# A change to a kernel

A Trainium2 kernel in raw Bass. Each change is traced through the code before it is run; then its result is given, and at the end why.

## The kernel

This version passes the check below. Parts that the changes do not touch are left out, as marked.

~~~python
from contextlib import ExitStack
import concourse.bass as bass
from concourse import mybir
ALU = mybir.AluOpType
ACT = mybir.ActivationFunctionType
AX_X = mybir.AxisListType.X
F32 = mybir.dt.float32
BF16 = mybir.dt.bfloat16
I32 = mybir.dt.int32
P = 128
EPS = 1e-5
TOP_K = 2
def xattn_moe_kernel(nc, x, ctx_in, wq, bq, wo, bo, gate_wt, gate_b, w1, b1, w3, b3, w2, b2,
                     sw1, sb1, sw3, sb3, sw2, sb2, out):
    B, S, D = x.shape
    T = B * S
    NT = T // P
    TB = S // P
    DK = 16
    H = D // DK
    GH = 4
    NG = H // GH
    KC = D // P
    E, _, F = w1.shape
    FC = -(-F // P)
    FL = F - (FC - 1) * P
    MAX_BLOCKS = (T * TOP_K + E * (P - 1)) // P
    assert S == 512 and D == 256 and H == 16 and FL % 32 == 0 and FL < P
    SCALE = float(DK) ** -0.5
# ... lines 30 to 37 stand in the diff
        def sb(name, shape, dt=F32):
            return stack.enter_context(nc.sbuf_tensor(name, shape, dt))
        def sem(name):
            return stack.enter_context(nc.semaphore(name))
        xres = sb("xres", [P, NT, D])
        xn = sb("xn", [P, NT, D])
# ... lines 44 to 47 left out
        ident = sb("ident", [P, P])
        ident_b = sb("ident_b", [P, P], BF16)
        stats = sb("stats", [P, TB, 6])
        mv = sb("mv", [P, TB, 2])
        var = sb("var", [P, TB])
        lnv = sb("lnv", [P, TB])
        y0 = sb("y0", [P, TB])
        newt = sb("newt", [P, TB])
        rstd = sb("rstd", [P, TB])
# ... lines 57 to 65 left out
        sb13_sb = sb("sb13_sb", [P, FC, 2])
        gw_sb = sb("gw_sb", [P, KC, E])
        gb_sb = sb("gb_sb", [P, E])
        W13_N, W2_N, B13_N = E * KC * 2 * F, E * FC * D, E * 2 * F
        QK_N, V_N, PR_N, VG_N = NG * GH * S // 2, NT * D, 8 * S, 2 * TB * GH * 32
        arena = sb("arena", [P, max(W13_N + W2_N + B13_N, 2 * QK_N + V_N + PR_N + VG_N)])
# ... lines 72 to 78 stand in the diff
        v_grp = arena[:, o:o + VG_N].rearrange("p (r j h d) -> p r j h d", r=2, j=TB, h=GH)
        w13_sb = arena[:, 0:W13_N].rearrange("p (e k f) -> p e k f", e=E, k=KC)
        w2_sb = arena[:, W13_N:W13_N + W2_N].rearrange("p (e c d) -> p e c d", e=E, c=FC)
        b13_sb = arena[:, W13_N + W2_N:W13_N + W2_N + B13_N].rearrange("p (e f) -> p e f", e=E)
        PB = [("cst", 2 * TB * D), ("xT", KC * S), ("cT", KC * S), ("kf", KC * S), ("qf", KC * S),
              ("qparts", 3 * KC * S // 2), ("kparts", 3 * KC * S // 2)]
        FB = [("x2T", KC * T), ("lgT", S), ("sa", 2 * S), ("sz", 2 * S), ("shT", FC * S)]
# ... lines 86 to 89 left out
        def carve(parts):
            at, got = 0, {}
# ... lines 92 to 103 left out
        x2T = fb["x2T"].rearrange("p (k t) -> p k t", k=KC)
        lgT = fb["lgT"]
        sh_a = fb["sa"].rearrange("p (r s) -> p r s", r=2)
        sh_z = fb["sz"].rearrange("p (r s) -> p r s", r=2)
        sh_hT = fb["shT"].rearrange("p (c s) -> p c s", c=FC)
# ... lines 109 to 143 left out
        ps = stack.enter_context(nc.psum_tensor("ps", [P, 8, 512], F32))
# ... lines 145 to 151 left out
        s_ew = sem("s_ew")
        s_x = [sem(f"s_x{b}") for b in range(B)]
        s_c = [sem(f"s_c{r}") for r in range(2)]
# ... lines 155 to 160 stand in the diff
        s_cTp = sem("s_cTp")
        s_xTp = sem("s_xTp")
        s_cT = sem("s_cT")
# ... lines 164 to 172 left out
        s_kd = sem("s_kd")
        s_qd = sem("s_qd")
        s_st = [sem(f"s_st{g}") for g in range(NG)]
        s_mrow = [sem(f"s_mrow{g}") for g in range(NG)]
        s_ones = sem("s_ones")
        s_rp = sem("s_rp")
        s_rc = sem("s_rc")
# ... lines 180 to 182 left out
        s_exp = sem("s_exp")
        s_pv = sem("s_pv")
        s_pvc = sem("s_pvc")
        s_vg = sem("s_vg")
        s_norm = sem("s_norm")
        s_gTp = sem("s_gTp")
        s_gT = sem("s_gT")
        s_gp = sem("s_gp")
        s_ge = sem("s_ge")
        s_glp = sem("s_glp")
        s_gl = sem("s_gl")
# ... lines 194 to 200 left out
        s_a1 = sem("s_a1")
        s_z1 = sem("s_z1")
        s_h1 = sem("s_h1")
        s_dn1 = sem("s_dn1")
        s_y1 = sem("s_y1")
# ... lines 206 to 220 left out
        def loop(eng, lo, hi, body):
            with eng.Fori(lo, hi) as i:
                body(i)
        def pairs(eng, n, body):
# ... lines 225 to 230 stand in the diff
        def ring_base(b):
            return PRE + PER + (PER + TB) * (b - 1) if not isinstance(b, int) or b else PRE
        def step_units(g, with_wo, with_s1, with_m):
            units = []
            for t in range(TB):
                if t == 1 and with_m:
                    units.append(("m", 0))
                if with_s1:
# ... lines 239 to 245 left out
        def batch_units(b):
            at, offs = 0, []
# ... lines 248 to 251 left out
        def bank_of(b, k):
            return (ring_base(b if isinstance(b, int) and b == 0 else 1) + k) % 3
        RING_END = ring_base(B - 1) + batch_units(B - 1)[1]
        block = stack.enter_context(nc.Block())
        @block.sync
        def _(sp):
            sp.dma_start(wq_sb[:, :, :], wq.rearrange("(k p) e -> p k e", p=P)).then_inc(s_wq, 16)
            sp.dma_start(bq_sb[:, :], bq.rearrange("(k p) -> p k", p=P)).then_inc(s_bq, 16)
            sp.wait_ge(s_const, 3)
            def load(b, r, n):
# ... lines 262 to 269 stand in the diff
                if b < 2:
                    load(b, b, 0)
                sp.dma_start(xres[:, TB * b:TB * b + TB, :], x_v[b]).then_inc(s_x[b], 16)
            for g in range(NG):
                for j in range(GH):
                    h = GH * g + j
                    sp.dma_start(wo_sb[32 * j:32 * j + DK, g, :], wo[DK * h:DK * h + DK, :]).then_inc(s_wo, 16)
            sp.dma_start(wo_sb[DK:DK + 1, 0, :], bo.rearrange("(a d) -> a d", a=1)).then_inc(s_wo, 16)
# ... lines 278 to 280 left out
            sp.dma_start(sw2_sb[0:FL, FC - 1, :], sw2[(FC - 1) * P:F, :]).then_inc(s_sw, 16)
            sp.dma_start(sw2_sb[FL:FL + 1, FC - 1, :], sb2.rearrange("(a d) -> a d", a=1)).then_inc(s_sw, 16)
            for n, bias in enumerate((sb1, sb3)):
                sp.dma_start(sb13_sb[:, 0:FC - 1, n], bias[0:(FC - 1) * P].rearrange("(c p) -> p c", p=P)).then_inc(s_sw, 16)
                sp.dma_start(sb13_sb[0:FL, FC - 1, n:n + 1], bias[(FC - 1) * P:F].rearrange("(p a) -> p a", a=1)).then_inc(s_sw, 16)
            sp.dma_start(gw_sb[:, :, :], gate_wt.rearrange("(k p) e -> p k e", p=P)).then_inc(s_sw, 16)
            sp.dma_start(gb_sb[:, :], gate_b.rearrange("(a e) -> a e", a=1).to_broadcast([P, E])).then_inc(s_sw, 16)
            sp.dma_start(xs_dram.rearrange("(n p) d -> p n d", p=P),
                         zrow[:, :].rearrange("p (a d) -> p a d", a=1).to_broadcast([P, MAX_BLOCKS, D])).then_inc(s_zero, 16)
# ... lines 290 to 317 stand in the diff
                _, _, _ = kinds(b, 0)
                last = isinstance(b, int) and b == B - 1
                for g in range(NG):
# ... lines 321 to 330 left out
            sp.wait_ge(s_vg, NG * B)
# ... lines 332 to 335 left out
            sp.dma_start(w2_sb[0:FL, :, FC - 1, :], w2[:, (FC - 1) * P:F, :].rearrange("e p d -> p e d")).then_inc(s_ew, 16)
            sp.dma_start(w2_sb[FL:FL + 1, :, FC - 1, :], b2.rearrange("(a e) d -> a e d", a=1)).then_inc(s_ew, 16)
            for n, bias in enumerate((b1, b3)):
                sp.dma_start(b13_sb[:, :, n * F:n * F + F],
                             bias.rearrange("(a e) f -> a e f", a=1).to_broadcast([P, E, F])).then_inc(s_ew, 16)
            sp.wait_ge(s_scat, 16 * TOP_K * NT)
# ... lines 342 to 359 left out
            for j in range(NT):
                sp.wait_ge(s_fin, j + 1)
                sp.dma_start(out_v[j], xres[:, j, :]).then_inc(s_out, 16)
            sp.wait_ge(s_out, 16 * NT)
        @block.gpsimd
        def _(pool):
            chain = [0]
            def link(ins):
                chain[0] += 1
                ins.then_inc(s_pool, 1)
                pool.wait_ge(s_pool, chain[0])
# ... lines 371 to 382 left out
            pool.iota(iota_e[:, :], [[1, E]], base=-E, channel_multiplier=0,
                      allow_small_or_imprecise_dtypes=True).then_inc(s_const, 1)
            pool.iota(iota_n[:, :], [[1, MAX_BLOCKS]], base=0, channel_multiplier=0,
                      allow_small_or_imprecise_dtypes=True).then_inc(s_const, 1)
            pool.iota(iota_c[:, :], [[P, NT]], base=0, channel_multiplier=0,
                      allow_small_or_imprecise_dtypes=True).then_inc(s_const, 1)
            link(pool.memset(tB[:, :, :], 0.0))
            pool.memset(tB[:, :, DK:DK + 1], 1.0).then_inc(s_const, 1)
# ... lines 391 to 397 stand in the diff
                pool.wait_ge(s_vp, 2 * b + 4)
                pool.tensor_tensor(kf[:, :, :], kf[:, :, :], kparts[:, 0, :, :], ALU.subtract).then_inc(s_pool, 1)
                pool.wait_ge(s_pool, 6 + 3 * b)
# ... lines 401 to 404 left out
                split(b)
            def v_group(b, g):
                i = NG * b + g
# ... lines 408 to 414 stand in the diff
            pool.wait_ge(s_route, 1)
            pool.wait_ge(s_zero, 16)
            for j in range(NT):
                for k in range(TOP_K):
                    pool.indirect_dma_start(
                        out=xs_dram, out_offset=bass.IndirectOffsetOnAxis(ap=slot[:, k, j:j + 1], axis=0),
# ... lines 421 to 423 left out
            for j in range(NT):
                if j >= 4:
                    pool.wait_ge(s_fin, j - 3)
                for k in range(TOP_K):
                    pool.indirect_dma_start(
                        out=gath[:, j % 4, k, :], out_offset=None, in_=os_dram,
                        in_offset=bass.IndirectOffsetOnAxis(ap=slot[:, k, j:j + 1], axis=0)).then_inc(s_g[j % 4], 16)
        @block.scalar
        def _(act):
            for s, n in ((s_cT, 2), (s_xT, 2), (s_kf, 2), (s_qf, 2), (s_exp, 2), (s_gT, 2), (s_ge, 1),
                         (s_xbe, 1), (s_h, 2), (s_hT, 1)):
                act.sem_inc(s, n)
            act.wait_ge(s_bq, 16)
            act.activation(bqs_sb[:, :], bq_sb[:, :], ACT.Copy, scale=SCALE).then_inc(s_act, 1)
            def rstd_guess(n):
                act.wait_ge(s_var, n + 1)
# ... lines 440 to 446 stand in the diff
                    act.wait_ge(s_cTp, 2 * b + c + 1)
                    act.activation(cT[:, c, :], ps[:, 2 + c, :], ACT.Copy).then_inc(s_cT, 1)
                act.wait_ge(s_qp, 2 * b + 2)
                for c in range(KC):
                    act.wait_ge(s_xTp, 2 * b + c + 1)
                    act.activation(xT[:, c, :], ps[:, c, :], ACT.Copy).then_inc(s_xT, 1)
# ... lines 453 to 463 left out
            loop(act, 0, B, evac)
            def exps(i):
                for t in range(TB):
                    act.wait_ge(s_pv, TB * i + t + 1)
                    for q in range(2):
                        act.wait_ge(s_s2, 2 * TB * i + 2 * t + q + 1)
                        r = 4 * (t % 2) + 2 * q
# ... lines 471 to 486 stand in the diff
                def first(c):
                    n = FC * b + c
                    rows = P if c < FC - 1 else FL
                    act.wait_ge(s_up1, n + 1)
                    act.activation(sh_a[0:rows, c % 2, :], ps[0:rows, 2 * (c % 2), :], ACT.Identity,
                                   bias=sb13_sb[0:rows, c, 0:1]).then_inc(s_a1, 1)
                def silu(c):
                    n = FC * b + c
                    rows = P if c < FC - 1 else FL
                    act.wait_ge(s_z1, n + 1)
                    if c == 0:
                        act.wait_ge(s_dn1, 4 * b + 4)
                    act.activation(sh_hT[0:rows, c, :], sh_z[0:rows, c % 2, :], ACT.Silu).then_inc(s_h1, 1)
                first(0)
                first(1)
                silu(0)
                first(2)
                silu(1)
                silu(2)
            loop(act, 0, B, shared)
            def x_evac(n, par):
                act.wait_ge(s_xbp, n + 3)
                act.wait_ge(s_up, n + 1)
                act.activation(xbT[:, par, :, :], ps[:, 0, 0:D].rearrange("p (k s) -> p k s", k=KC),
                               ACT.Copy).then_inc(s_xbe, 1)
# ... lines 512 to 515 left out
            def h_evac(n, par):
# ... lines 517 to 520 left out
                act.activation(e_hT[0:FL, par, FC - 1, :], ps[0:FL, 5, (FC - 1) * P:FC * P], ACT.Copy).then_inc(s_hT, 1)
# ... lines 522 to 532 left out
                h_evac(n, n % 2)
        @block.vector
# ... lines 535 to 586 stand in the diff
                dve.wait_ge(s_dve, c0 + 2)
                dve.tensor_copy(qparts[:, 1, :, :], qf[:, :, :]).then_inc(s_dve, 1)
                dve.wait_ge(s_dve, c0 + 3)
                dve.tensor_tensor(qparts[:, 2, :, :], qf[:, :, :], qparts[:, 1, :, :], ALU.subtract).then_inc(s_qs, 1)
            loop(dve, 0, B, project)
            at[0] += 3 * B
            STEP = GH * TB + 1 + 3
            A0 = at[0]
            def scores_tile(n, bank, u, par):
                dve.wait_ge(s_rp, n + 1)
                dve.tensor_reduce(nmax[:, par, u:u + 1], ps[:, BR + bank, :], AX_X, ALU.max, negate=True).then_inc(s_rc, 1)
            def max_parts(n, par, last_unit, c0):
                dve.wait_ge(s_rc, 3 + last_unit + 1)
                dve.wait_ge(s_rp, last_unit + 1)
                dve.tensor_copy(mparts[:, 0, :], nmax[:, par, :]).then_inc(s_dve, 1)
                dve.wait_ge(s_dve, c0 + 1)
                dve.tensor_tensor(mparts[:, 1, :], nmax[:, par, :], mparts[:, 0, :], ALU.subtract).then_inc(s_mp, 1)
            def max_rows(n, bank, after):
                dve.wait_ge(s_rp, n + 1)
# ... lines 606 to 622 stand in the diff
            dve.wait_ge(s_const, 11)
            for n in range(2):
                for u in range(GH * TB):
                    k = n * (GH * TB + 1) + u
                    scores_tile(k, k % 3, u, n)
                if n == 0:
                    max_parts(0, 0, GH * TB - 1, A0)
                    m_unit = GH * TB
                    max_rows(m_unit, m_unit % 3, lambda: None)
                    dve.wait_ge(s_mT, 1)
                    dve.sem_inc(s_rc, 1)
            max_parts(1, 1, PRE - 1, A0 + 1)
            A1 = A0 + 2
            def steps(b):
                offs, total = batch_units(b)
                rb = ring_base(b)
                for g in range(NG):
                    i = NG * b + g
                    with_wo, with_s1, with_m = kinds(b, g)
# ... lines 642 to 666 stand in the diff
            steps(0)
            loop(dve, 1, B - 1, steps)
            steps(B - 1)
            normalise(NG * B - 1, NG - 1, A1 + 3 * (NG * B) - 4)
            for j in range(TB):
# ... lines 672 to 688 stand in the diff
                dve.wait_ge(s_dve, c[0])
            def over_e(v):
                return v.rearrange("p (j a) -> p j a", a=1).to_broadcast([P, NT, E])
            def over_j(v):
                return v.rearrange("p (a e) -> p a e", a=1).to_broadcast([P, NT, E])
# ... lines 694 to 700 left out
            for k in range(TOP_K):
                link(dve.reduce_max(rt1[:, :], bia[:, :, :], axis=AX_X))
                link(dve.tensor_tensor(cand[:, :, :], bia[:, :, :], over_e(rt1[:, :]), ALU.is_equal))
                link(dve.tensor_tensor(cand[:, :, :], cand[:, :, :], over_j(iota_e[:, :]), ALU.mult))
                link(dve.tensor_reduce(rt2[:, :], cand[:, :, :], AX_X, ALU.min))
                link(dve.tensor_tensor(oneh[:, k, :, :], over_j(iota_e[:, :]), over_e(rt2[:, :]), ALU.is_equal))
                link(dve.tensor_tensor(cand[:, :, :], sco[:, :, :], oneh[:, k, :, :], ALU.mult))
                link(dve.reduce_sum(rw[:, k, :], cand[:, :, :], axis=AX_X))
                if k + 1 < TOP_K:
# ... lines 710 to 715 stand in the diff
            link(dve.memset(cum[:, 0, :], 0.0))
            for j in range(NT):
                link(dve.tensor_tensor(cum[:, j + 1, :], whole[:, j, :], cum[:, j, :], ALU.add))
            link(dve.tensor_tensor(cmpc[:, :, :],
                                   cum[:, NT, :].rearrange("p (e a) -> p e a", a=1).to_broadcast([P, E, NT]),
                                   iota_c[:, :].rearrange("p (a n) -> p a n", a=1).to_broadcast([P, E, NT]), ALU.is_gt))
# ... lines 722 to 733 left out
            link(dve.tensor_tensor(cand[:, :, :], before, cum[:, 0:NT, :], ALU.add))
            link(dve.tensor_tensor(cand[:, :, :], cand[:, :, :], over_j(off[:, :]), ALU.add))
            for k in range(TOP_K):
# ... lines 737 to 761 stand in the diff
            dve.wait_ge(s_ew, 16 * (3 * E + 4))
            def blocks(n, par):
                ex = dve.value_load(blk[0:1, bass.ds(n, 1)], min_val=0, max_val=E - 1)
                dve.wait_ge(s_up, n + 3)
                dve.tensor_tensor(e_a[:, :], ps[:, 1 + 2 * par, 0:F], b13_sb[:, ex, 0:F], ALU.add).then_inc(s_dve, 1)
                dve.tensor_tensor(e_c[:, :], ps[:, 2 + 2 * par, 0:F], b13_sb[:, ex, F:2 * F], ALU.add).then_inc(s_upc, 1)
                dve.wait_ge(s_dve, A3 + 1 + n)
                dve.wait_ge(s_upc, n + 3)
                dve.wait_ge(s_h, n + 1)
                dve.tensor_tensor(e_z[:, par, :], e_a[:, :], e_c[:, :], ALU.mult).then_inc(s_z, 1)
# ... lines 772 to 786 left out
            for j in range(NT):
                dve.wait_ge(s_g[j % 4], 32 * (j // 4) + 32)
                dve.scalar_tensor_tensor(xres[:, j, :], gath[:, j % 4, 0, :], rw[:, 0, j:j + 1], xres[:, j, :],
                                         ALU.mult, ALU.add).then_inc(s_dve, 1)
                dve.wait_ge(s_dve, A4 + j + 1)
                dve.scalar_tensor_tensor(xres[:, j, :], gath[:, j % 4, 1, :], rw[:, 1, j:j + 1], xres[:, j, :],
                                         ALU.mult, ALU.add).then_inc(s_fin, 1)
        @block.tensor
        def _(pe):
            for s, n in ((s_kp, 2), (s_qp, 2), (s_vp, 2), (s_pv, 2), (s_glp, 1), (s_dn1, 4), (s_xbp, 2),
                         (s_up, 2), (s_hp, 2), (s_o, 2)):
                pe.sem_inc(s, n)
            pe.wait_ge(s_const, 11)
            pe.wait_ge(s_wq, 16)
            def project(b, par, r):
# ... lines 802 to 807 left out
                pe.wait_ge(s_xn, b + 1)
                pe.wait_ge(s_xT, 2 * b + 2)
                for c in range(KC):
                    for j in range(TB):
                        ins = pe.transpose(ps[:, c, P * j:P * j + P], xn_tile(b, j, c), ident[:, :])
                    ins.then_inc(s_xTp, 1)
# ... lines 814 to 834 left out
            def xn_tile(b, j, c):
                return xn[:, TB * b + j, P * c:P * c + P]
# ... lines 837 to 839 left out
            pe.wait_ge(s_qf, 2 + 2 * B)
            pe.wait_ge(s_ones, 3)
# ... lines 842 to 848 stand in the diff
                pe.wait_ge(s_mp, i + 1)
                pe.transpose(ps[0:2 * GH * TB, BR + bank, 0:P // 2].bitcast(BF16),
                             mparts[:, :, :].rearrange("p a b -> p (a b)"), ident_b[:, :]).then_inc(s_rp, 1)
            def out_projection(n, bank, j):
                pe.wait_ge(s_rc, n + 1)
                for g in range(NG):
                    ins = pe.matmul(ps[:, BR + bank, 0:D], aT[:, g, P * j:P * j + P], wo_sb[:, g, :],
                                    start=(g == 0), stop=(g == NG - 1))
                ins.then_inc(s_rp, 1)
            def weighted_sum(i, g, t):
                pe.wait_ge(s_exp, 2 + 2 * TB * i + 2 * t + 2)
                if t == 0:
                    pe.wait_ge(s_pvc, i + 1)
                    pe.wait_ge(s_vg, i + 1)
                for j in range(GH):
                    ins = pe.matmul(ps[32 * j:32 * j + 32, BPV, :], v_grp[:, g % 2, t, j, :],
# ... lines 865 to 871 stand in the diff
                if n == 0:
                    maxima(GH * TB, (GH * TB) % 3, 0)
            def steps(b):
                offs, total = batch_units(b)
                rb = ring_base(b)
                for g in range(NG):
                    i = NG * b + g
                    with_wo, with_s1, with_m = kinds(b, g)
                    k = offs[g]
# ... lines 881 to 893 stand in the diff
                            k += 1
                        if with_s1:
                            for c in range(TB):
                                scores_for_max(rb + k, bank_of(b, k), (g + 2) % NG, t * TB + c)
# ... lines 898 to 902 left out
                    if g == 0 and with_wo:
                        pe.wait_ge(s_norm, NG * b)
                        for j in range(TB):
                            out_projection(rb + k, bank_of(b, k), j)
                            k += 1
            pe.wait_ge(s_wo, 16 * (H + 1))
            steps(0)
# ... lines 910 to 939 stand in the diff
                sel = selb[:, :, :].rearrange("p j e -> p (j e)")
                pe.matmul(ps[:, 4, 0:NT * E], tri[:, :], sel, start=True, stop=True)
                pe.matmul(ps[:, 4, NT * E:2 * NT * E], ones_b[:, :], sel, start=True, stop=True).then_inc(s_cnt, 1)
            def shared(b):
                def up(c):
                    n = FC * b + c
                    rows = P if c < FC - 1 else FL
                    if not (isinstance(b, int) and b == 0 and c < 2):
                        pe.wait_ge(s_z1, n - 1)
                    for half in range(2):
# ... lines 950 to 956 stand in the diff
                pe.wait_ge(s_h1, FC * b + FC)
                pe.wait_ge(s_y1, 2 * b + 1)
                for j in range(TB):
                    for c in range(FC):
                        rows = P if c < FC - 1 else FL + 1
# ... lines 962 to 972 stand in the diff
                pe.wait_ge(s_xbe, n + 1)
                for k in range(KC):
                    ins = pe.transpose(ps[:, 0, P * k:P * k + P], xb[:, par, P * k:P * k + P], ident[:, :])
# ... lines 976 to 978 left out
                for half in range(2):
# ... lines 980 to 983 left out
            def down(n, par):
# ... lines 985 to 987 left out
                for c in range(FC):
                    rows = P if c < FC - 1 else FL
# ... lines 990 to 993 left out
                for c in range(FC):
                    rows = P if c < FC - 1 else FL + 1
# ... lines 996 to 1011 left out
def kernel(**inputs):
    import numpy as _np
# ... lines 1014 to 1017 left out
    arrays, args = {}, []
    for name in _NAMES:
# ... lines 1020 to 1025 stand in the diff
    shape = inputs["x"].shape
    out = nc.dram_tensor("out_x", shape, _mybir.dt.float32, kind="ExternalOutput").ap()
    xattn_moe_kernel(nc, *args, out)
    r = _run(nc, [arrays], core_ids=[0])
    return r.results[0]["out_x"]
~~~

## The check

Each version is built for the chip and then run in the instruction-level simulator with its race detector on. The run must end, and the outputs must be finite and agree with the reference within bounds. A version can fail by a data race, a semaphore race, a deadlock, NaN or inf, wrong values, a read of memory that it has not written, or a refusal by the build. The simulator fills memory that was never written with NaN and refuses most reads of bytes that still belong to an earlier tile.

## Change 1, to the kernel above

~~~diff
--- before.py
+++ after.py
@@ -30,8 +30,8 @@
     x_v = x.rearrange("b (j p) d -> b p j d", p=P)
     ctx_v = ctx_in.rearrange("b (j p) d -> b p j d", p=P)
     out_v = out.rearrange("b (j p) d -> (b j) p d", p=P)
-    q_dram = nc.dram_tensor("q_parts", (B, NG, 3, DK, GH, S), BF16).ap()
-    k_dram = nc.dram_tensor("k_parts", (B, NG, 3, DK, GH, S), BF16).ap()
+    q_dram = nc.dram_tensor("q_parts", (B, 3 * NG, DK, GH * S), BF16).ap()
+    k_dram = nc.dram_tensor("k_parts", (B, 3 * NG, DK, GH * S), BF16).ap()
     xs_dram = nc.dram_tensor("slot_rows", (MAX_BLOCKS * P, D), F32).ap()
     os_dram = nc.dram_tensor("slot_results", (MAX_BLOCKS * P, D), F32).ap()
     with ExitStack() as stack:
@@ -72,7 +72,7 @@
         q_st = arena[:, 0:QK_N].bitcast(BF16).rearrange("p (g h s) -> p g h s", g=NG, h=GH)
         k_st = arena[:, QK_N:2 * QK_N].bitcast(BF16).rearrange("p (g h s) -> p g h s", g=NG, h=GH)
         o = 2 * QK_N
-        v_all = arena[:, o:o + V_N].rearrange("p (j h d) -> p j h d", j=NT, h=H)
+        v_all = arena[:, o:o + V_N].rearrange("p (j g d h) -> p j g d h", j=NT, g=NG, h=GH)
         o += V_N
         probs = arena[:, o:o + PR_N].rearrange("p (r s) -> p r s", r=8)
         o += PR_N
@@ -155,6 +155,7 @@
         s_dve = sem("s_dve")
         s_act = sem("s_act")
         s_pool = sem("s_pool")
+        s_ln = sem("s_ln")
         s_var = sem("s_var")
         s_y0 = sem("s_y0")
         s_xn = sem("s_xn")
@@ -225,6 +226,7 @@
             with eng.Fori(0, n // 2) as r:
                 for par in range(2):
                     body(2 * r + par, par, r)
+        SR = 7 * DK
         PRE = 2 * GH * TB + 1
         PER = NG * (GH * TB + 1)
         BR, BS2, BPV = 0, 3, 7
@@ -262,8 +264,8 @@
                 if n:
                     sp.wait_ge(s_cTp, 2 * (b - 1))
                 sp.dma_start(cst[:, r, :, :], ctx_v[b]).then_inc(s_c[r], 16)
-            sp.sem_inc(s_kd, 16 * 12)
-            sp.sem_inc(s_qd, 16 * 12)
+            sp.sem_inc(s_kd, 16)
+            sp.sem_inc(s_qd, 16)
             for r in range(2):
                 sp.sem_inc(s_os[r], 16)
             for b in range(B):
@@ -290,28 +292,35 @@
             def parts_out(b, par, r):
                 for ready, parts, dram, s in ((s_ks, kparts, k_dram, s_kd), (s_qs, qparts, q_dram, s_qd)):
                     sp.wait_ge(ready, b + 2)
-                    for part in range(3):
-                        for c in range(KC):
-                            for gg in range(2):
-                                sp.dma_start(dram[b, 2 * c + gg, part].rearrange("d h s -> h d s"),
-                                             parts[64 * gg:64 * gg + 64, part, c, :]).then_inc(s, 16)
+                    sp.dma_start(dram[b].rearrange("(n g) d (h s) -> (g d h) n s", g=NG // KC, s=S),
+                                 parts.rearrange("p t k s -> p (t k) s")).then_inc(s, 16)
+            def stacks(b, g):
+                qd, kd = (dram[b].rearrange("(t g) d s -> g t d s", g=NG)[g] for dram in (q_dram, k_dram))
+                for part in range(2):
+                    rows = slice(3 * DK * part, 3 * DK * (part + 1))
+                    sp.dma_start(q_st[rows, g, :, :].rearrange("p h s -> p (h s)"),
+                                 qd[part:part + 1].to_broadcast([3, DK, GH * S])).then_inc(s_st[g], 16)
+                    sp.dma_start(k_st[rows, g, :, :].rearrange("p h s -> p (h s)"), kd).then_inc(s_st[g], 16)
+                rows = slice(6 * DK, 7 * DK)
+                sp.dma_start(q_st[rows, g, :, :].rearrange("p h s -> p (h s)"), qd[2]).then_inc(s_st[g], 16)
+                sp.dma_start(k_st[rows, g, :, :].rearrange("p h s -> p (h s)"), kd[0]).then_inc(s_st[g], 16)
             parts_out(0, 0, 0)
-            for b in range(2, B):
-                load(b, b % 2, 1)
-                parts_out(b - 1, 0, 0)
-            parts_out(B - 1, 0, 0)
-            def stacks(b, g):
-                for dst, dram, rows in ((q_st, q_dram, (0, 0, 0, 1, 1, 2)), (k_st, k_dram, (0, 1, 2, 0, 1, 0))):
-                    for n, part in enumerate(rows):
-                        sp.dma_start(dst[DK * n:DK * n + DK, g, :, :], dram[b, g, part]).then_inc(s_st[g], 16)
-            sp.wait_ge(s_kd, 16 * 12 * (B + 1))
-            sp.wait_ge(s_qd, 16 * 12 * (B + 1))
+            load(2, 0, 1)
+            sp.wait_ge(s_ones, 3)
+            sp.wait_ge(s_kd, 32)
+            sp.wait_ge(s_qd, 32)
             for g in range(NG):
                 stacks(0, g)
+            for b in range(1, B):
+                parts_out(b, 0, 0)
+                if b + 2 < B:
+                    load(b + 2, b % 2, 1)
+            sp.wait_ge(s_kd, 16 * (B + 1))
+            sp.wait_ge(s_qd, 16 * (B + 1))
             def mrow(b, g, n):
                 sp.wait_ge(s_mT, n + 1)
                 for part in range(2):
-                    sp.dma_start(q_st[96 + part:97 + part, g, :, :],
+                    sp.dma_start(q_st[SR + part:SR + part + 1, g, :, :],
                                  mT[GH * TB * part:GH * TB * (part + 1), :]).then_inc(s_mrow[g], 16)
             mrow(0, 0, 0)
             def steps(b):
@@ -391,7 +400,7 @@
             pool.sem_inc(s_ks, 1)
             def split(b):
                 pool.wait_ge(s_kf, 2 * b + 4)
-                pool.wait_ge(s_kd, 16 * 12 * (b + 1))
+                pool.wait_ge(s_kd, 16 * (b + 1))
                 pool.wait_ge(s_pool, 4 + 3 * b)
                 pool.tensor_copy(kparts[:, 0, :, :], kf[:, :, :]).then_inc(s_pool, 1)
                 pool.wait_ge(s_pool, 5 + 3 * b)
@@ -408,7 +417,7 @@
                 if i >= 2:
                     pool.wait_ge(s_pv, TB * (i - 1) + 2)
                 pool.tensor_copy(v_grp[:, g % 2, :, :, 0:DK],
-                                 v_all[:, TB * b:TB * b + TB, GH * g:GH * g + GH, :]).then_inc(s_vg, 1)
+                                 v_all[:, TB * b:TB * b + TB, g, :, :].rearrange("p j d h -> p j h d")).then_inc(s_vg, 1)
             pool.wait_ge(s_v, 2 + 2 * B)
             for i in range(NG * B):
                 v_group(i // NG, i % NG)
@@ -440,7 +449,8 @@
                 act.activation(lnv[:, :], var[:, :], ACT.Ln).then_inc(s_act, 1)
                 act.wait_ge(s_act, n + 2)
                 act.activation(y0[:, :], lnv[:, :], ACT.Exp, scale=-0.5).then_inc(s_y0, 1)
-            loop(act, 0, B, rstd_guess)
+            for n in range(B):
+                rstd_guess(n)
             def evac(b):
                 act.wait_ge(s_kp, 2 * b + 2)
                 for c in range(KC):
@@ -471,16 +481,24 @@
                         act.activation(probs[:, r:r + 2, :], ps[:, BS2 + 2 * q:BS2 + 2 * q + 2, :],
                                        ACT.Exp).then_inc(s_exp, 1)
             act.wait_ge(s_v, 2 + 2 * B)
-            loop(act, 0, NG * B, exps)
-            loop(act, B, 2 * B, rstd_guess)
+            for i in range(NG):
+                exps(i)
+            def exps_and_guess(b):
+                for g in range(NG):
+                    exps(NG * b + g)
+                    if g == 1:
+                        rstd_guess(B - 1 + b)
+            loop(act, 1, B, exps_and_guess)
             def g_evac(b):
                 for c in range(KC):
                     act.wait_ge(s_gTp, 2 * b + c + 1)
-                    act.activation(x2T[:, c, bass.ds(S * b, S)], ps[:, c, :], ACT.Copy).then_inc(s_gT, 1)
+                    act.activation(x2T[:, c, bass.ds(S * b, S)], ps[:, 3 + c, :], ACT.Copy).then_inc(s_gT, 1)
                 act.wait_ge(s_gp, b + 1)
                 act.wait_ge(s_glp, b + 1)
-                act.activation(lgT[0:E, :], ps[0:E, 2, :], ACT.Copy).then_inc(s_ge, 1)
-            loop(act, 0, B, g_evac)
+                act.activation(lgT[0:E, :], ps[0:E, 5, :], ACT.Copy).then_inc(s_ge, 1)
+            g_evac(0)
+            rstd_guess(2 * B - 1)
+            loop(act, 1, B, g_evac)
             act.wait_ge(s_lsh, 1)
             act.activation(lex[:, :, :], lsh[:, :, :], ACT.Exp).then_inc(s_lex, 1)
             def shared(b):
@@ -535,52 +553,57 @@
         def _(dve):
             for s, n in ((s_v, 2), (s_qs, 1), (s_rc, 3), (s_pvc, 1), (s_gl, 1), (s_y1, 1), (s_upc, 2), (s_oe, 2)):
                 dve.sem_inc(s, n)
-            dve.memset(k_st[96:98, :, :, :], 1.0).then_inc(s_ones, 1)
+            dve.memset(k_st[96:128, :, :, :], 1.0).then_inc(s_ones, 1)
             for r in range(2):
                 dve.memset(v_grp[:, r, :, :, DK:32], 1.0).then_inc(s_ones, 1)
             N_LN = 2 * TB + 4
-            def layer_norm(n, b, base, arrived):
-                c0 = base + N_LN * b
-                k = [0]
-                def link(ins):
-                    k[0] += 1
-                    ins.then_inc(s_dve, 1)
-                def await_chain():
-                    dve.wait_ge(s_dve, c0 + k[0])
-                arrived()
+            def norm_stats(n, b):
                 for j in range(TB):
-                    link(dve.bn_stats(stats[:, j, :], xres[:, TB * b + j, :]))
-                await_chain()
+                    dve.bn_stats(stats[:, j, :], xres[:, TB * b + j, :]).then_inc(s_ln, 1)
+            def norm_means(n):
                 for j in range(TB):
-                    ins = dve.bn_aggr(mv[:, j, :], stats[:, j, :])
-                    link(ins)
-                await_chain()
+                    dve.bn_aggr(mv[:, j, :], stats[:, j, :]).then_inc(s_ln, 1)
+            def norm_var(n):
+                dve.wait_ge(s_ln, N_LN * n + 2 * TB)
                 dve.tensor_scalar_add(var[:, :], mv[:, :, 1], EPS).then_inc(s_var, 1)
+            def norm_rstd(n):
+                c0 = N_LN * n + 2 * TB
                 dve.wait_ge(s_y0, n + 1)
                 dve.wait_ge(s_var, n + 1)
-                link(dve.tensor_tensor(newt[:, :], y0[:, :], y0[:, :], ALU.mult))
-                await_chain()
-                link(dve.tensor_tensor(newt[:, :], newt[:, :], var[:, :], ALU.mult))
-                await_chain()
-                link(dve.tensor_scalar(newt[:, :], newt[:, :], -0.5, 1.5, ALU.mult, ALU.add))
-                await_chain()
-                link(dve.tensor_tensor(rstd[:, :], newt[:, :], y0[:, :], ALU.mult))
-                await_chain()
+                dve.tensor_tensor(newt[:, :], y0[:, :], y0[:, :], ALU.mult).then_inc(s_ln, 1)
+                dve.wait_ge(s_ln, c0 + 1)
+                dve.tensor_tensor(newt[:, :], newt[:, :], var[:, :], ALU.mult).then_inc(s_ln, 1)
+                dve.wait_ge(s_ln, c0 + 2)
+                dve.tensor_scalar(newt[:, :], newt[:, :], -0.5, 1.5, ALU.mult, ALU.add).then_inc(s_ln, 1)
+                dve.wait_ge(s_ln, c0 + 3)
+                dve.tensor_tensor(rstd[:, :], newt[:, :], y0[:, :], ALU.mult).then_inc(s_ln, 1)
+            def norm_apply(n, b):
+                dve.wait_ge(s_ln, N_LN * (n + 1))
                 for j in range(TB):
                     ins = dve.tensor_scalar(xn[:, TB * b + j, :], xres[:, TB * b + j, :], mv[:, j, 0:1],
                                             rstd[:, j:j + 1], ALU.subtract, ALU.mult)
                 ins.then_inc(s_xn, 1)
+            def layer_norm(n, b):
+                norm_stats(n, b)
+                dve.wait_ge(s_ln, N_LN * n + TB)
+                norm_means(n)
+                norm_var(n)
+                norm_rstd(n)
+                norm_apply(n, b)
             for b in range(B):
-                layer_norm(b, b, 0, lambda: dve.wait_ge(s_x[b], 16))
-            at = [N_LN * B]
+                dve.wait_ge(s_x[b], 16)
+                if b:
+                    dve.wait_ge(s_xn, b)
+                layer_norm(b, b)
+            at = [0]
             def project(b):
                 for half in range(2):
                     dve.wait_ge(s_vp, 2 * b + half + 3)
-                    dve.tensor_copy(v_all[:, bass.ds(TB * b + 2 * half, 2), :, :].rearrange("p j h d -> p (j h d)"),
+                    dve.tensor_copy(v_all[:, bass.ds(TB * b + 2 * half, 2), :, :, :].rearrange("p j g d h -> p (j g d h)"),
                                     ps[:, 2 + half, :]).then_inc(s_v, 1)
-                c0 = N_LN * B + 3 * b
+                c0 = 3 * b
                 dve.wait_ge(s_qf, 2 * b + 4)
-                dve.wait_ge(s_qd, 16 * 12 * (b + 1))
+                dve.wait_ge(s_qd, 16 * (b + 1))
                 dve.tensor_copy(qparts[:, 0, :, :], qf[:, :, :]).then_inc(s_dve, 1)
                 dve.wait_ge(s_dve, c0 + 1)
                 dve.tensor_tensor(qf[:, :, :], qf[:, :, :], qparts[:, 0, :, :], ALU.subtract).then_inc(s_dve, 1)
@@ -606,17 +629,25 @@
                 after()
                 dve.tensor_copy(mT[:, :], ps[0:2 * GH * TB, BR + bank, 0:P // 2].bitcast(BF16)).then_inc(s_mT, 1)
                 dve.wait_ge(s_mT, 1)
-            def normalise(i, g, c0):
+            def outputs_copy(i):
                 dve.wait_ge(s_pv, 2 + TB * i + TB)
                 dve.transpose(tA[:, :, :].rearrange("p a b -> p (a b)"), ps[:, BPV, :]).then_inc(s_pvc, 1)
+            def outputs_rsum(i, c0):
                 dve.wait_ge(s_pvc, i + 2)
                 dve.reciprocal(rsum[:, :], tA[:, :, DK]).then_inc(s_dve, 1)
+            def outputs_scale(i, c0):
                 dve.wait_ge(s_dve, c0 + 1)
                 dve.tensor_tensor(tB[:, :, 0:DK], tA[:, :, 0:DK],
                                   rsum[:, :].rearrange("p (a b) -> p a b", b=1).to_broadcast([P, S // 32, DK]),
                                   ALU.mult).then_inc(s_dve, 1)
+            def outputs_back(i, g, c0):
                 dve.wait_ge(s_dve, c0 + 2)
                 dve.transpose(aT[:, g, :], tB[:, :, :].rearrange("p a b -> p (a b)")).then_inc(s_norm, 1)
+            def normalise(i, g, c0):
+                outputs_copy(i)
+                outputs_rsum(i, c0)
+                outputs_scale(i, c0)
+                outputs_back(i, g, c0)
             def x_one(n, bank, tile, k):
                 dve.wait_ge(s_rp, n + 1)
                 dve.tensor_tensor(xres[:, tile, :], ps[:, BR + bank, 0:D], xres[:, tile, :], ALU.add).then_inc(s_rc, 1)
@@ -642,25 +673,47 @@
                     units = step_units(g, with_wo, with_s1, with_m)
                     c0 = A1 + 3 * i - 2 if with_m else A1 + 3 * i - 3
                     first_step = isinstance(i, int) and i == 0
-                    normed = False
+                    if not first_step and not with_s1:
+                        normalise(i - 1, (g - 1) % NG, c0)
                     for k, (kind, u) in enumerate(units):
                         n = rb + offs[g] + k
                         bank = bank_of(b, offs[g] + k)
-                        if not first_step and not normed and (k == TB or not with_s1):
-                            normalise(i - 1, (g - 1) % NG, c0)
-                            normed = True
                         if kind == "s1":
                             if u == 0:
                                 dve.wait_ge(s_mp, i + 1)
+                                if g == 1 and with_wo:
+                                    dve.wait_ge(s_rc, rb + offs[1] + 3)
+                            if g == 1 and with_wo and u == 10:
+                                dve.wait_ge(s_ln, N_LN * (B - 1 + b) + TB)
                             scores_tile(n, bank, u, g % 2)
+                            if u == 4 and not first_step:
+                                outputs_copy(i - 1)
+                            if u == 5 and not first_step:
+                                outputs_rsum(i - 1, c0)
+                            if u == 6 and not first_step:
+                                outputs_scale(i - 1, c0)
+                            if u == 7 and not first_step:
+                                outputs_back(i - 1, (g - 1) % NG, c0)
+                            if g == 1 and with_wo:
+                                if u == 0:
+                                    norm_stats(B - 1 + b, b - 1)
+                                if u == 10:
+                                    norm_means(B - 1 + b)
+                                if u == 11:
+                                    norm_var(B - 1 + b)
+                            if g == 2 and u == 8 and with_wo:
+                                norm_rstd(B - 1 + b)
+                            if g == 2 and u == 9 and with_wo:
+                                norm_apply(B - 1 + b, b - 1)
                         elif kind == "m":
                             max_rows(n, bank, lambda: dve.wait_ge(s_mrow[g], 32 * (b + 1)))
                             dve.wait_ge(s_mT, i + 2)
                             dve.sem_inc(s_rc, 1)
                         else:
                             x_one(n, bank, TB * (b - 1) + u, k)
-                    if not first_step and not normed:
-                        normalise(i - 1, (g - 1) % NG, c0)
+                    if g == 2 and with_wo and not with_s1:
+                        norm_rstd(B - 1 + b)
+                        norm_apply(B - 1 + b, b - 1)
                     if with_s1:
                         s1_last = max(k for k, (kind, u) in enumerate(units) if kind == "s1")
                         max_parts(i + 2, g % 2, rb + offs[g] + s1_last, c0 + 2)
@@ -672,17 +725,32 @@
                 x_one(RING_END + j, (bank_of(1, 0) + (RING_END - ring_base(1)) + j) % 3, TB * (B - 1) + j, j)
             A2 = A1 + 3 * NG * B - 4 + 2
             dve.wait_ge(s_rc, 3 + RING_END + TB)
-            dve.wait_ge(s_xTp, 2 * B)
-            for b in range(B):
-                layer_norm(B + b, b, A2, lambda: None)
-            c = [A2 + N_LN * B]
+            layer_norm(2 * B - 1, B - 1)
+            c = [A2]
             def logits(b):
                 dve.wait_ge(s_glp, b + 2)
                 dve.tensor_copy(lg[:, bass.ds(TB * b, TB), :],
-                                ps[:, 3, 0:TB * E].rearrange("p (j e) -> p j e", j=TB)).then_inc(s_gl, 1)
+                                ps[:, 6, 0:TB * E].rearrange("p (j e) -> p j e", j=TB)).then_inc(s_gl, 1)
             loop(dve, 0, B, logits)
             dve.wait_ge(s_gl, 1 + B)
             dve.wait_ge(s_sw, 16 * 11)
+            def shared(b):
+                for c in range(FC):
+                    n = FC * b + c
+                    rows = P if c < FC - 1 else FL
+                    dve.wait_ge(s_a1, n + 1)
+                    if not isinstance(b, int) or n >= 2:
+                        dve.wait_ge(s_h1, n - 1)
+                    dve.scalar_tensor_tensor(sh_z[0:rows, c % 2, :], ps[0:rows, 2 * (c % 2) + 1, :],
+                                             sb13_sb[0:rows, c, 1:2], sh_a[0:rows, c % 2, :],
+                                             ALU.add, ALU.mult).then_inc(s_z1, 1)
+                for j in range(TB):
+                    dve.wait_ge(s_dn1, 4 * b + j + 5)
+                    if j % 2 == 1:
+                        tile = TB * b + j - 1
+                        dve.tensor_tensor(xres[:, bass.ds(tile, 2), :],
+                                          ps[:, 6 + j // 2, :].rearrange("p (j d) -> p j d", j=2),
+                                          xres[:, bass.ds(tile, 2), :], ALU.add).then_inc(s_y1, 1)
             def link(ins):
                 c[0] += 1
                 ins.then_inc(s_dve, 1)
@@ -710,6 +778,8 @@
                     link(dve.scalar_tensor_tensor(bia[:, :, :], oneh[:, k, :, :], -3.0e38, bia[:, :, :],
                                                   ALU.mult, ALU.add))
             dve.tensor_tensor(selb[:, :, :], oneh[:, 0, :, :], oneh[:, 1, :, :], ALU.add).then_inc(s_sel, 1)
+            link(dve.memset(sh_hT[96:128, FC - 1, :], 1.0))
+            shared(0)
             dve.wait_ge(s_cnt, 1)
             before = ps[:, 4, 0:NT * E].rearrange("p (j e) -> p j e", j=NT)
             whole = ps[:, 4, NT * E:2 * NT * E].rearrange("p (j e) -> p j e", j=NT)
@@ -737,25 +807,7 @@
                 link(dve.tensor_tensor(lsh[:, :, :], cand[:, :, :], oneh[:, k, :, :], ALU.mult))
                 link(dve.reduce_sum(slotf[:, k, :], lsh[:, :, :], axis=AX_X))
             dve.tensor_copy(slot[:, :, :], slotf[:, :, :]).then_inc(s_route, 1)
-            link(dve.memset(sh_hT[96:128, FC - 1, :], 1.0))
-            def shared(b):
-                for c in range(FC):
-                    n = FC * b + c
-                    rows = P if c < FC - 1 else FL
-                    dve.wait_ge(s_a1, n + 1)
-                    if not isinstance(n, int):
-                        dve.wait_ge(s_h1, n - 1) if c >= 2 else None
-                    dve.scalar_tensor_tensor(sh_z[0:rows, c % 2, :], ps[0:rows, 2 * (c % 2) + 1, :],
-                                             sb13_sb[0:rows, c, 1:2], sh_a[0:rows, c % 2, :],
-                                             ALU.add, ALU.mult).then_inc(s_z1, 1)
-                for j in range(TB):
-                    dve.wait_ge(s_dn1, 4 * b + j + 5)
-                    if j % 2 == 1:
-                        tile = TB * b + j - 1
-                        dve.tensor_tensor(xres[:, bass.ds(tile, 2), :],
-                                          ps[:, 6 + j // 2, :].rearrange("p (j d) -> p j d", j=2),
-                                          xres[:, bass.ds(tile, 2), :], ALU.add).then_inc(s_y1, 1)
-            loop(dve, 0, B, shared)
+            loop(dve, 1, B, shared)
             dve.wait_ge(s_up1, FC * B)
             link(dve.memset(e_hT[96:128, :, FC - 1, :], 1.0))
             A3 = c[0]
@@ -842,7 +894,7 @@
             def scores_for_max(n, bank, slot_, u):
                 j, c = u // TB, u % TB
                 pe.wait_ge(s_rc, n + 1)
-                pe.matmul(ps[:, BR + bank, :], q_st[0:96, slot_, j, P * c:P * c + P], k_st[0:96, slot_, j, :],
+                pe.matmul(ps[:, BR + bank, :], q_st[0:SR, slot_, j, P * c:P * c + P], k_st[0:SR, slot_, j, :],
                           start=True, stop=True).then_inc(s_rp, 1)
             def maxima(n, bank, i):
                 pe.wait_ge(s_rc, n + 1)
@@ -865,7 +917,7 @@
                                     probs[:, 4 * (t % 2) + j, :], start=(t == 0), stop=(t == TB - 1))
                 ins.then_inc(s_pv, 1)
             for n in range(2):
-                pe.wait_ge(s_st[n], 16 * 12)
+                pe.wait_ge(s_st[n], 16 * 6)
                 for u in range(GH * TB):
                     k = n * (GH * TB + 1) + u
                     scores_for_max(k, k % 3, n, u)
@@ -881,13 +933,13 @@
                     pe.wait_ge(s_mrow[g], 32 * (b + 1))
                     if with_s1:
                         b2_ = b if g + 2 < NG else b + 1
-                        pe.wait_ge(s_st[(g + 2) % NG], 16 * 12 * (b2_ + 1))
+                        pe.wait_ge(s_st[(g + 2) % NG], 16 * 6 * (b2_ + 1))
                     for t in range(TB):
                         for q in range(2):
                             pe.wait_ge(s_exp, 2 * TB * i + 2 * t + q + 1)
                             for j in (2 * q, 2 * q + 1):
-                                ins = pe.matmul(ps[:, BS2 + j, :], k_st[0:98, g, j, P * t:P * t + P],
-                                                q_st[0:98, g, j, :], start=True, stop=True)
+                                ins = pe.matmul(ps[:, BS2 + j, :], k_st[0:SR + 2, g, j, P * t:P * t + P],
+                                                q_st[0:SR + 2, g, j, :], start=True, stop=True)
                             ins.then_inc(s_s2, 1)
                         if t == 1 and with_m:
                             maxima(rb + k, bank_of(b, k), i + 1)
@@ -910,30 +962,31 @@
             loop(pe, 1, B - 1, steps)
             steps(B - 1)
             weighted_sum(NG * B - 1, NG - 1, TB - 1)
-            pe.wait_ge(s_norm, NG * B)
-            for j in range(TB):
-                out_projection(RING_END + j, (bank_of(1, 0) + (RING_END - ring_base(1)) + j) % 3, j)
-            pe.wait_ge(s_rc, 3 + RING_END + TB)
+            pe.wait_ge(s_exp, 2 + 2 * TB * NG * B)
             pe.wait_ge(s_sw, 16 * 11)
             def router(b):
                 pe.wait_ge(s_xn, B + b + 1)
                 pe.wait_ge(s_gT, 2 * b + 2)
                 for c in range(KC):
                     for j in range(TB):
-                        ins = pe.transpose(ps[:, c, P * j:P * j + P], xn_tile(b, j, c), ident[:, :])
+                        ins = pe.transpose(ps[:, 3 + c, P * j:P * j + P], xn_tile(b, j, c), ident[:, :])
                     ins.then_inc(s_gTp, 1)
                 pe.wait_ge(s_gT, 2 * b + 4)
                 pe.wait_ge(s_ge, b + 1)
                 for k in range(KC):
-                    ins = pe.matmul(ps[0:E, 2, :], gw_sb[:, k, :], x2T[:, k, S * b:S * b + S],
+                    ins = pe.matmul(ps[0:E, 5, :], gw_sb[:, k, :], x2T[:, k, bass.ds(S * b, S)],
                                     start=(k == 0), stop=(k == KC - 1))
                 ins.then_inc(s_gp, 1)
                 pe.wait_ge(s_ge, b + 2)
                 pe.wait_ge(s_gl, b + 1)
                 for j in range(TB):
-                    ins = pe.transpose(ps[:, 3, E * j:E * j + E], lgT[0:E, P * j:P * j + P], ident[0:E, 0:E])
+                    ins = pe.transpose(ps[:, 6, E * j:E * j + E], lgT[0:E, P * j:P * j + P], ident[0:E, 0:E])
                 ins.then_inc(s_glp, 1)
-            for b in range(B):
+            router(0)
+            pe.wait_ge(s_norm, NG * B)
+            for j in range(TB):
+                out_projection(RING_END + j, (bank_of(1, 0) + (RING_END - ring_base(1)) + j) % 3, j)
+            for b in range(1, B):
                 router(b)
             def counts():
                 pe.wait_ge(s_sel, 1)
@@ -950,7 +1003,7 @@
                         for k in range(KC):
                             ins = pe.matmul(ps[0:rows, 2 * (c % 2) + half, :],
                                             sw13_sb[:, k, F * half + P * c:F * half + P * c + rows],
-                                            x2T[:, k, S * b:S * b + S], start=(k == 0), stop=(k == KC - 1))
+                                            x2T[:, k, bass.ds(S * b, S)], start=(k == 0), stop=(k == KC - 1))
                     ins.then_inc(s_up1, 1)
                 for c in range(FC):
                     up(c)
@@ -962,11 +1015,14 @@
                         ins = pe.matmul(ps[:, 6 + j // 2, D * (j % 2):D * (j % 2) + D], sh_hT[0:rows, c, P * j:P * j + P],
                                         sw2_sb[0:rows, c, :], start=(c == 0), stop=(c == FC - 1))
                     ins.then_inc(s_dn1, 1)
+            pe.wait_ge(s_rc, 3 + RING_END + TB)
+            pe.wait_ge(s_gl, 1 + B)
+            shared(0)
             counts()
-            for b in range(B):
-                shared(b)
+            loop(pe, 1, B, shared)
             pe.wait_ge(s_ew, 16 * (3 * E + 4))
             pe.wait_ge(s_y1, 1 + 2 * B)
+            pe.wait_ge(s_z1, FC * B)
             def up(n, par, r):
                 ex = pe.value_load(blk[0:1, bass.ds(n, 1)], min_val=0, max_val=E - 1)
                 pe.wait_ge(s_xb[par], 16 * r + 16)
@@ -1020,6 +1076,8 @@
         a = _np.asarray(inputs[name])
         if name == "L0_ffn_gate_w":
             a = a.T
+        if name in ("L0_xattn_Wq", "L0_xattn_bq"):
+            a = _np.swapaxes(a.reshape(a.shape[:-1] + (4, 4, 16)), -1, -2).reshape(a.shape)
         a = _np.ascontiguousarray(a)
         arrays[f"in_{name}"] = a
         args.append(nc.dram_tensor(f"in_{name}", a.shape, _mybir.dt.from_np(a.dtype), kind="ExternalInput").ap())
~~~

### Trace

1. Inventory, in diff order.
 - `q_dram`/`k_dram` become `(B, 3*NG, DK, GH*S)`, and `v_all` becomes `(j g d h)`.
 - New semaphore `s_ln`; `SR = 112`.
 - SP: credits of 16, one DMA per tensor in `parts_out`, six DMAs per stack, stacks(0) issued early, `load` reordered, m rows at 112/113.
 - Pool: `s_kd` thresholds and the `v_grp` copy.
 - ACT: unrolled exps, `rstd_guess` placed inside, router banks 3, 4, 5.
 - DVE: ones on rows 96:128, norm split on `s_ln`, `normalise` split in four, second norm spread over the steps, `logits` on bank 6, `shared(0)` before the counts are read.
 - PE: K of 112 and 114, `16*6` waits, router(0) before the last projection, shared(0) before counts.
 - Host: Wq and bq columns permuted.

2. Is the permutation consistent? Host reshape `(4,4,16)` with the last two axes swapped gives column `64g+4d+h`. In chunk c, partition p = 64gg+4d+h. `"(n g) d (h s) -> (g d h) n s"` with g=2 has strides g 32768, d 2048, h 512. They fold into one step of 512 over 128 rows. On the other side `(t k)` gives n = 2t+c, so the DRAM row is 4t+2c+gg = 4t+group. `"(t g) d s"` with g=4 reads exactly that row. V columns are g,d,h too, and the Pool copy turns `p j d h` into `p j h d`, 4x4x16 on both sides. `wo_sb` keeps rows 32j+d, which matches the unpermuted Wo. How V gets its bias is left out, but the host permutes bq along with Wq.

3. Stack contents. Rows 0-47 hold q0 three times against k0,k1,k2; rows 48-95 hold q1 three times against k0,k1,k2; rows 96-111 hold q2 against k0. That is the old six products plus q1·k2. Elements are 48x2048 on both sides of each large DMA. Nothing rearranges SBUF partitions into later dims: the destination keeps partitions in dim 0, and the repetition is on the DRAM source, which the Trainium skill's DMA page allows.

4. Could the wide `dve.memset(k_st[96:128...])` erase DMA data in rows 96-111? SP has `sp.wait_ge(s_ones, 3)` before the first stack, and the three memsets give exactly 3. Rows 112/113 stay one and meet the `SR + part` rows. The memset starts at partition 96 with 32 partitions.

5. Stack counts. Two parts times two DMAs plus two is six, so 96 per stack; PE waits for 96 and then `16*6*(b2_+1)`. `s_kd` starts at 16 and parts_out(0) makes 32, which SP awaits. Pool's split(1) waits for 32 before rewriting `kparts`; the `s_ks` wait keeps parts_out(1) after split(1), so only one K transfer is in flight. Q is the same through `s_qd`. The closing wait is 16(B+1).

6. SP order. load(2) waits `s_cTp >= 2`, which project(0) supplies, and precedes the stacks. For b=1, parts_out(1) and then load(3, slot 1) wait for 4. parts_out(1) needs projection 1, whose context came in with the initial loads. No cycle follows. `load(2,...)` needs B of at least 3; the size of B is not printed, and the batch loops suggest more than two.

7. First norms. Per norm `s_ln` gains 4+4+4 = 12 = N_LN. For n=0: means wait 4, var waits 8, newton waits 9, 10, 11, apply waits 12. At n=1 `mv` and `rstd` are reused, and `dve.wait_ge(s_xn, b)` orders the earlier reads. Norms have left `s_dve`, so projection's base 3b and `at = [0]` agree.

8. Second norms. For b=1 the norm is n=B. At g=1,u=0 the wait is `rb+offs[1]+3`; `s_rc` starts at 3 and gains one per unit, so every x_one of step 0 has completed. Stats follow, and u=10 waits 12n+4 before the means. u=11 issues var after 12n+8. Rstd and apply come at g=2,u=8/9, or at the end of that step in batch B-1, where g=2 has no s1. The tail does n=2B-1. This relies on `with_wo` holding for all g of b>0; `kinds` is left out, yet PE's `if g == 0 and with_wo` implies it is not tied to g.

9. The removed `wait_ge(s_xTp, 2*B)` guarded xn against PE's transposes. PE now reaches scoring only after `s_qf >= 2+2B`, and DVE's score tiles wait for `s_rp` behind that. Those transposes are complete.

10. Does ACT deadlock in `exps_and_guess`? After exps(4b+1) it waits `s_var`, which DVE issues at u=11 of that same step. Units up to 11 need PE's t=2 scores, and PE's need for exps is met by exps(4b+1) already running. DVE needs `s_y0` only at step 2, u=8; ACT has then passed its guess. `y0` is overwritten only after a newer `s_var`, behind the DVE reads.

11. Is the later `outputs_copy` a cycle with bank 7? DVE now takes u=4 first, then waits `s_pv >= 2+4i`. PE's weighted_sum(i,0) waits `s_pvc >= i+1`. The printed order puts the t=1 maxima and scores u=4..7 before the left-out lines 898-902, where weighted sums appear to sit. PE can issue through u=6 and gets u=7's credit once u=4 is read. DVE's copy needs only the sum for i-1. The four pieces keep c0+1, c0+2, and max_parts waits c0+3.

12. Router(0) early: banks 3-6 held scores. `s_exp >= 2+2*TB*NG*B` means every exp has read them; projection uses banks 0-2. ACT g_evac(0) needs only PE, then rstd_guess(2B-1) needs DVE after x_one, which needs PE's out_projection after router(0). The chain is acyclic. router(1) waits `s_gl >= 2` for bank 6 and `s_gT >= 4` for banks 3/4. Whether `x2T` shares bytes with `aT` depends on left-out allocation lines.

13. shared(0) early: PE awaits all `s_rc` (banks 0-2) and `s_gl >= 1+B` (bank 6). Bank 3 was evacuated before router(B-1)'s matmul, and bank 7's last copy precedes x_one. DVE sets row 96 of sh_hT, then runs c=0,1,2; n=2 waits `s_h1 >= 1`. For b=1,c=0 the slot of the old c=2 is covered by the `s_dn1` waits of batch 0, behind PE's `s_h1` wait. PE then runs counts in bank 4, disjoint from banks 0-3, 6, 7, so DVE reading it beside shared(1) is clean. ACT shared(0) needs `s_lsh`, produced earlier on DVE. The expert phase waits `s_y1 >= 1+2B`, after the routing reads.

14. Weighing. No printed line yields a fault. The riskiest new access is DVE's write of xn and reads of xres inside the steps; `dve.wait_ge(s_rc, rb + offs[1] + 3)` closes the xres side and the `s_rp` chain the xn side. Remaining doubt lies in unseen carving and `kinds`. The forecast is that the version passes.

Verdict before the run: it passes the check (chance of passing: 79 in 100).

### Result

The version passed the check.

## Why change 1 passed

A near version deadlocked:

~~~text
DeadlockException: Deadlock detected!
simulate(): machine quiescent with 20 timeline(s) still parked — deadlock:
  core 0 I-1107: parked on SemWait { wait: SyncWait { sync_type: semaphore, id: 117, ant_name: Some("s_var"), wait_mode: sem_ge_imm, wait_value: Some(8), wait_reg: None }, receive_overhead_ns: 8 }
  core 0 I-2377: parked on SemWait { wait: SyncWait { sync_type: semaphore, id: 143, ant_name: Some("s_rp"), wait_mode: sem_ge_imm, wait_value: Some(285), wait_reg: None }, receive_overhead_ns: 7 }
[cut]
~~~

From that version to this one:

~~~diff
--- before.py
+++ after.py
@@ -490,5 +490,4 @@
                         rstd_guess(B - 1 + b)
             loop(act, 1, B, exps_and_guess)
-            rstd_guess(2 * B - 1)
             def g_evac(b):
                 for c in range(KC):
@@ -498,5 +497,7 @@
                 act.wait_ge(s_glp, b + 1)
                 act.activation(lgT[0:E, :], ps[0:E, 5, :], ACT.Copy).then_inc(s_ge, 1)
-            loop(act, 0, B, g_evac)
+            g_evac(0)
+            rstd_guess(2 * B - 1)
+            loop(act, 1, B, g_evac)
             act.wait_ge(s_lsh, 1)
             act.activation(lex[:, :, :], lsh[:, :, :], ACT.Exp).then_inc(s_lex, 1)
~~~

The place most open to a cycle is the handover from the last step to the router. PE now runs `router(0)` before the last `out_projection`. After its transposes it waits `pe.wait_ge(s_gT, 2 * b + 4)`, which only ACT's `g_evac(0)` can meet. DVE's last `x_one` units need that projection, and `layer_norm(2 * B - 1, B - 1)`, the source of the last `s_var`, follows them. ACT must therefore evacuate first: `g_evac(0)` stands before `rstd_guess(2 * B - 1)`. Router(0) itself needs nothing new from DVE: `s_gl` starts at 1 and the wait is for 1.

The near version had the two calls reversed. I-1107 waits for `s_var` at 8, which is n + 1 with n = 2B - 1, so B is 4. I-2377 waits for `s_rp` at 285, and is likely the first tail `x_one` with `RING_END` 284. ring_base(3) is 33 + 68 + 2·72 = 245; the last batch's 39 units are inferred, since `kinds` is left out. PE's own wait on `s_gT` is likely in the cut part. ACT waits for DVE, DVE for PE, PE for ACT. The rule, that each engine's stream waits in program order, comes from the code and the message. On a chip the reversed order would likely hang as well; not run.

The trace in hindsight. Step 12 decided it: "ACT g_evac(0) needs only PE, then rstd_guess(2B-1) needs DVE after x_one", the very chain that the near version closes into a cycle. It left out that router(0)'s wait on `s_gl` is met by the initial 1. Step 14 ranked the `xn` writes as riskiest and passed over this order. Steps 2, 8, 11, 12 and 13 leaned on left-out lines: the bias of V, `kinds`, the place of the weighted sums, the overlap of `x2T` with `aT`, the source of `s_lsh`. The pass settles these for the simulator. Step 6's doubt about B is settled by the message: B is 4.

To carry over. When one engine's work is moved ahead of a tail that another engine depends on, walk the waits of all engines across the handover in program order, and check that each evacuation the moved work needs is issued before its engine waits on anything behind that tail.
